# A change to a kernel

A Trainium2 kernel in raw Bass. Each change is traced through the code before it is run; then its result is given, and at the end why.

## The inputs

From the reference program:

~~~python
kernel_name = 'mk_adaln_ffn_d4_seqx_r8_f31e35'
~~~

The reference program's inputs, by name, type and shape:

~~~text
x: float32 [128, 32, 128]
cond_1024: float32 [128, 128]
L0_cond_W_router: float32 [8, 256]
L0_cond_router_bias: float32 [8]
L0_cond_s_w1: float32 [2, 256, 128]
L0_cond_s_w3: float32 [2, 256, 128]
L0_cond_s_w2: float32 [2, 128, 256]
L0_cond_r_w1: float32 [8, 128, 128]
L0_cond_r_w2: float32 [8, 128, 128]
L0_ffn_gate_w: float32 [128, 8]
L0_ffn_w1: float32 [8, 128, 512]
L0_ffn_w2: float32 [8, 512, 128]
L1_cond_Wx: float32 [128, 512]
L1_cond_Wh: float32 [128, 512]
L1_cond_b: float32 [512]
L1_ffn_w1: float32 [512, 128]
L1_ffn_conv_w: float32 [512, 1, 3]
L1_ffn_conv_b: float32 [512]
L1_ffn_w2: float32 [128, 512]
L2_cond_Wx: float32 [128, 128]
L2_cond_Wh: float32 [128, 128]
L2_cond_b: float32 [128]
L2_ffn_W1: float32 [512, 128]
L2_ffn_b1: float32 [512]
L2_ffn_W2: float32 [128, 512]
L2_ffn_b2: float32 [128]
L3_cond_W: float32 [128, 256]
L3_cond_b: float32 [128]
L3_cond_alpha: float32 [128]
L3_ffn_W_r: float32 [128, 128]
L3_ffn_W_k: float32 [128, 128]
L3_ffn_W_v: float32 [128, 128]
L3_ffn_mu_r: float32 [128]
L3_ffn_mu_k: float32 [128]
~~~

## The kernel

This version passes the check below. Parts that the changes do not touch are left out, as marked.

~~~python
from contextlib import ExitStack
import concourse.bass as bass
from concourse import mybir
F32 = mybir.dt.float32
BF16 = mybir.dt.bfloat16
F32R = mybir.dt.float32r
U32 = mybir.dt.uint32
ALU = mybir.AluOpType
ACT = mybir.ActivationFunctionType
X = mybir.AxisListType.X
N, T, C = 128, 32, 128
P = 128
TOK = N * T
NTILE = TOK // P
SEQ_TILE = P // T
E = 8
BANK = 512
HS_TILES = 4
CHUNK = 512
NCHUNK = TOK // CHUNK
TILES_CHUNK = CHUNK // P
CAP = 2 * T // E
H0 = 512
HT = H0 // P
SLOT_TILE = SEQ_TILE * E * CAP
SLOT_E = SEQ_TILE * CAP
GROUPS = 4
TILES_GROUP = NTILE // GROUPS
SLOT_GE = TILES_GROUP * SLOT_E
# ... lines 30 to 32 left out
def ds(start, size):
    return bass.ds(start, size)
def build_program(nc, t, out):
# ... lines 36 to 38 left out
    def sem(name):
        return ctx.enter_context(nc.semaphore(name))
    with ctx:
        pe, act, dve, pool, sp = nc.tensor, nc.scalar, nc.vector, nc.gpsimd, nc.sync
        bank = [ctx.enter_context(nc.psum_tensor(f"bank{i}", [P, BANK], F32)) for i in range(8)]
        xT = sb("xT", [P, TOK])
# ... lines 45 to 48 left out
        ident = sb("ident", [P, P])
# ... lines 50 to 69 left out
        with ExitStack() as layer0:
# ... lines 71 to 220 left out
            th = [sb0(f"th{k}", [P, CHUNK]) for k in range(2)]
            pb = [sb0(f"pb{k}", [P, CHUNK]) for k in range(2)]
            gl = [in_x1(f"gl{k}", k * CHUNK, CHUNK) for k in range(2)]
            hidden = [sb0(f"hidden{k}", [P, CHUNK]) for k in range(3)]
# ... lines 225 to 239 left out
            ctok_low0 = sb0("ctok_low0", [P, CHUNK], F32R)
# ... lines 241 to 246 left out
            hidden_hl = [[sbb(f"hidden{u}_{k}", [P, CHUNK], F32R) for k in ("high", "low")] for u in range(3)]
            x_hl = [[sbb(f"x{par}_{k}", [P, CHUNK], F32R) for k in ("high", "low")] for par in range(2)]
            s_split, s_whi, s_xs = sem("s_split"), sem("s_whi"), sem("s_xs")
            def split(hl, src, done, count):
                high, low = hl
                dve.tensor_copy(high[:, :], src).then_inc(done, 1)
                dve.wait_ge(done, count)
                return dve.tensor_tensor(low[:, :], src, high[:, :].bitcast(F32), ALU.subtract).then_inc(done, 1)
# ... lines 255 to 264 stand in the diff
                pe.matmul(dst, wh[:, cols], vl[:, :], start=False, stop=False)
                return pe.matmul(dst, wl[:, cols], vh[:, :], start=False, stop=stop)
            s_ab, s_th, s_p, s_q = sem("s_ab"), sem("s_th"), sem("s_p"), sem("s_q")
            s_r, s_gelu, s_gg = sem("s_r"), sem("s_gelu"), sem("s_gg")
            s_hi, s_lo, s_down = sem("s_hi"), sem("s_lo"), sem("s_down")
            s_gr, s_acc, s_tr, s_ct, s_sc, s_sce = ([sem("s_gr0"), sem("s_gr1")], sem("s_acc"), sem("s_tr"), sem("s_ct"),
                                                    sem("s_sc"), sem("s_sce"))
            NSH, NRO = HS_TILES, E
            UNITS = [u for j in range(NSH) for u in (("sh", j), ("ro", 2 * j), ("ro", 2 * j + 1))]
            NUNITS, LEAD_B = len(UNITS), 3
            ab_bank, r_bank, acc_bank = [(bank[0], bank[1]), (bank[2], bank[3])], bank[4:6], bank[6:8]
            def first_products(c, par, unit, last=False):
                kind, j = unit
                cols = slice(j * P, (j + 1) * P)
                if unit == UNITS[0]:
                    pe.wait_ge(s_xs, 2 * c + 2)
                if kind == "sh":
                    k = c * NSH + j
                    for b, w in zip(ab_bank[j % 2], (sw1_hl, sw3_hl)):
                        if b is ab_bank[j % 2][0] and not (below(c, 1) and j < 2):
                            pe.wait_ge(s_q, k - 1)
                        product(b[:, :], w, cols, x_hl[par], True, True).then_inc(s_ab, 1)
                else:
                    k = c * NRO + j
                    if not (below(c, 1) and j < 2):
                        pe.wait_ge(s_gelu if below(c, 1) else s_gg, k - 1)
                    product(r_bank[j % 2][:, :], rw1_hl, cols, x_hl[par], True, True).then_inc(s_r, 1)
            def hidden_free(c, u):
                if not (below(c, 1) and u < 3):
                    dve.wait_ge(s_lo, c * NUNITS + (u - 2))
            def hidden_high(c, u, unit):
                kind, j = unit
                if kind == "sh":
                    act.wait_ge(s_q, c * NSH + j + 1)
                else:
                    act.wait_ge(s_gg, c * NRO + j + 1)
# ... lines 301 to 311 stand in the diff
                                   ALU.subtract).then_inc(s_lo, 1)
            def second_product(c, par, u, unit):
                kind, j = unit
                if u == 0 and not (below(c, 2)):
                    pe.wait_ge(s_sce, c - 1)
                pe.wait_ge(s_lo, c * NUNITS + (u + 1))
                product(acc_bank[par][:, :], sw2_hl if kind == "sh" else rw2_hl, slice(j * P, (j + 1) * P),
                        hidden_hl[u % 3], u == 0, u == NUNITS - 1).then_inc(s_down, 1)
            def chunk_transposes(c, par):
                pe.wait_ge(s_acc, c + 1)
                for i in range(TILES_CHUNK):
                    mm = pe.transpose(acc_bank[par][:, i * P:(i + 1) * P], cst[:, i * P:(i + 1) * P], ident[:, :])
                mm.then_inc(s_tr, 1)
            def chunk_scores(c, par, last=False):
                if not last:
                    pe.wait_ge(s_ct, c + 1)
                dst = bank[5] if last else acc_bank[par]
                for i in range(TILES_CHUNK):
                    mm = pe.matmul(dst[:, i * E:(i + 1) * E], cst[:, i * P:(i + 1) * P], gate_w[:, :],
                                   start=True, stop=True)
                mm.then_inc(s_sc, 1)
            def chunk_evacuate(c, par):
                act.wait_ge(s_down, (c + 1) * NUNITS)
                if not (below(c, 1)):
                    act.wait_ge(s_sc, c)
                act.copy(cst[:, :], acc_bank[par][:, :]).then_inc(s_acc, 1)
            def chunk_store_tokens(c, par):
                dve.wait_ge(s_tr, c + 1)
                dve.tensor_copy(ctok[:, ds(c * TILES_CHUNK, TILES_CHUNK), :].rearrange("p i k -> p (i k)"),
                                acc_bank[par][:, :]).then_inc(s_ct, 1)
            def chunk_store_scores(c, par, last=False):
                src = bank[5] if last else acc_bank[par]
# ... lines 344 to 346 left out
            def load_gate_rows(c, par):
                sp.wait_ge(s_gg, (c - 1) * NRO)
# ... lines 349 to 353 left out
            def shared_on_vector(c, u, j):
# ... lines 355 to 361 left out
                dve.tensor_tensor(hidden[u % 3][:, :], pb[j % 2][:, :], ab_bank[j % 2][1][:, :], ALU.mult).then_inc(s_q, 1)
            def routed_gelu(c, j):
                act.wait_ge(s_r, c * NRO + j + 1)
                act.activation(r_bank[j % 2][:, :], r_bank[j % 2][:, :], ACT.Gelu).then_inc(s_gelu, 1)
            def routed_gated(c, par, j, u):
                dve.wait_ge(s_gelu, c * NRO + j + 1)
                dve.tensor_tensor(hidden[u % 3][:, :].rearrange("p (i k) -> p i k", k=P),
                                  r_bank[j % 2][:, :].rearrange("p (i k) -> p i k", k=P),
                                  gate_rows[par][:, :, j, :], ALU.mult).then_inc(s_gg, 1)
            CHOICE_CHUNK, LAST_GATHER = 5, (8, 9, 10, 11)
            def chunk(c, par, last=False):
                n = len(UNITS)
                units = UNITS
                for u in range(n):
# ... lines 376 to 379 left out
                    if c == CHOICE_CHUNK + 1 and u == 0:
# ... lines 381 to 383 left out
                    elif not last:
# ... lines 385 to 391 left out
                    if c == CHOICE_CHUNK and u == 7:
# ... lines 393 to 396 left out
                    if last and u in LAST_GATHER:
                        if u == LAST_GATHER[0]:
                            pe.wait_ge(s_q, NCHUNK * NSH)
                        gather_product(LAST_GATHER.index(u))
                for u, (kind, j) in enumerate(units):
                    if kind == "sh":
                        k = c * NSH + j
# ... lines 404 to 414 stand in the diff
                    if u == 3 and not last:
                        x_high(c + 1, 1 - par)
# ... lines 417 to 422 stand in the diff
                if last:
                    hidden_high(c, n - 1, units[n - 1])
                    for q in range(3):
                        gather_copy(q, (0,), act, s_gx)
                for u in range(n):
                    hidden_low(c, u)
                    if u == 6 and not last:
                        x_low(c + 1, 1 - par)
# ... lines 431 to 446 stand in the diff
                        chunk_store_scores(0, 0)
                    if u == (10 if last else 9):
                        chunk_store_scores(c - 1, 1 - par)
                    if c == CHOICE_CHUNK - 1 and u == 10:
                        choice_scores(0)
                    if c == CHOICE_CHUNK and u == 3:
                        choice_probs(0)
                    if last and u in (1, 2):
# ... lines 455 to 462 stand in the diff
                        choice_tables(0, None, (3,))
# ... lines 464 to 473 stand in the diff
                    load_gate_rows(c + 1, 1 - par)
                if c == 2:
                    sp.wait_ge(s_gtc, 3)
                    sp.dma_start(g_dram[192:256, :], gatesT[0:64, 0, :]).then_inc(s_ga, 16)
                    sp.wait_ge(s_ga, 48)
                if c == CHOICE_CHUNK:
                    choice_store(0)
                if c == CHOICE_CHUNK + 1:
# ... lines 482 to 486 left out
            def load_expert(c):
                sp.dma_start(w1[:, ds(c, 1), :], t["f_w1"][:, ds(c, 1), :]).then_inc(s_wffn, 16)
                sp.dma_start(w2[:, ds(c, 1), :, :], t["f_w2"][:, ds(c, 1), :, :]).then_inc(s_wffn, 16)
            s_sel, s_l2, s_l2m, s_lg, s_exp = sem("s_sel"), sem("s_l2"), sem("s_l2m"), sem("s_lg"), sem("s_exp")
            s_da, s_gb, s_gt, s_gtc, s_ga = sem("s_da"), sem("s_gb"), sem("s_gt"), sem("s_gtc"), sem("s_ga")
# ... lines 492 to 497 left out
            V_RO0, V_RO1 = 2 * NSH, 2 * NSH + NRO
            PART0, PART1, PART2 = (0, 8, 4, 5, 31), (8, 24, 4, 5, 78), (24, 32, 3, 2, 109)
            first_r = bank[0:2]
            s_warm = sem("s_warm")
            def split_moe(k):
                hl, w = MOE[k]
                act.wait_ge(s_wmoe[k], 16)
                if hl is sw2_hl:
                    act.mul(w[:, :], w[:, :], 1.0 / 16.0).then_inc(s_sw2, 1)
                    act.wait_ge(s_sw2, 1)
                act.copy(hl[0][:, :], w[:, :]).then_inc(s_whi, 1)
            def split_moe_low(k, half=None):
# ... lines 510 to 513 left out
                ins = pool.tensor_tensor(hl[1][:, cols], w[:, cols], hl[0][:, cols].bitcast(F32), ALU.subtract)
                ins.then_inc(s_split, 1)
            def logits(lo, hi):
                for i in range(lo, hi):
                    mm = pe.matmul(ps_logit[:, i * E:(i + 1) * E], xT[:, i * P:(i + 1) * P], wr_x[:, :],
                                   start=False, stop=True, skip_group_check=True)
                return mm
            def gate_columns(j):
                if j >= 2:
                    pe.wait_ge(s_gg, j - 1)
                for i in range(TILES_CHUNK):
                    mm = pe.transpose(bank[2 + j % 2][:, i * P:(i + 1) * P], gates[:, i, j:j + 1].to_broadcast([P, P]),
                                      ident[:, :])
                mm.then_inc(s_gb, 1)
# ... lines 528 to 532 left out
            def first_shared():
                for k, (b, (wh, wl)) in enumerate(zip(ab_bank[0], (sw1_hl, sw3_hl))):
                    pe.wait_ge(s_whi, k + 1)
                    pe.matmul(b[:, :], wh[:, 0:P], x_hl[0][0][:, :], start=True, stop=False)
                    if k == 0:
                        pe.wait_ge(s_xs, 2)
                    pe.matmul(b[:, :], wh[:, 0:P], x_hl[0][1][:, :], start=False, stop=False)
            def first_shared_low():
                for k, (b, (wh, wl)) in enumerate(zip(ab_bank[0], (sw1_hl, sw3_hl))):
                    pe.wait_ge(s_split, k + 1)
                    pe.matmul(b[:, :], wl[:, 0:P], x_hl[0][0][:, :], start=False, stop=True).then_inc(s_ab, 1)
# ... lines 544 to 706 left out
            def part_views(part):
                lo, hi, b, _, _ = part
# ... lines 709 to 715 left out
            def route_bias(part):
                lo, hi = part[0:2]
# ... lines 718 to 741 left out
            def route_chosen(part):
                lo, hi = part[0:2]
# ... lines 744 to 747 left out
            def route_share(part):
                lo, hi = part[0:2]
# ... lines 750 to 756 left out
            def route_gates(part):
                lo, hi = part[0:2]
# ... lines 759 to 781 left out
            def first_chunks_dve():
# ... lines 783 to 831 left out
                for j in range(NRO):
# ... lines 833 to 835 left out
                    routed_gated(1, 1, j, V_RO1 + j)
                    if j == 0:
                        dve.wait_ge(s_gg, NRO)
# ... lines 839 to 853 left out
            def first_low(v):
                pool.wait_ge(s_hi, v + 1)
                pool.tensor_tensor(hidden_hl[v % 3][1][:, :], hidden[v % 3][:, :], hidden_hl[v % 3][0][:, :].bitcast(F32),
                                   ALU.subtract).then_inc(s_lo, 1)
            def first_chunks_pool():
# ... lines 859 to 864 left out
                x_low(1, 1)
                first_low(2)
                first_low(3)
                for v in range(4, 2 * NUNITS):
# ... lines 869 to 876 stand in the diff
                sp.wait_ge(s_gtc, 1)
                sp.dma_start(g_dram[32:64, :], gatesT[0:32, 0, :]).then_inc(s_ga, 16)
                sp.wait_ge(s_ga, 16)
# ... lines 880 to 885 left out
            s_dc, s_ac, s_pc, s_vc = sem("s_dc"), sem("s_ac"), sem("s_pc"), sem("s_vc")
            s_sr, s_srt, s_slots = sem("s_sr"), sem("s_srt"), sem("s_slots")
# ... lines 888 to 890 left out
            def dve_c(ins):
                step_c[0] += 1
                ins.then_inc(s_dc, 1)
# ... lines 894 to 896 left out
            def choice_scores(h):
# ... lines 898 to 900 left out
                dve_c(dve.tensor_tensor(sc, sc, mx.to_broadcast([P, HALF, E]), ALU.subtract))
# ... lines 902 to 911 left out
            def choice_transpose(h, dst):
                pe.wait_ge(s_dc, h * TABLES + PROBS)
                pe.transpose(dst[:, 0:P], tiles_of(sel, h).rearrange("p i e -> p (i e)"), ident[:, :]).then_inc(s_pc, 1)
            def choice_tables(h, src, sequences=range(SEQ_TILE)):
# ... lines 916 to 918 left out
                for b in sequences:
                    seq = probT[:, h, b * T:(b + 1) * T]
# ... lines 921 to 938 left out
            def slots_transpose(h, dst):
                pe.wait_ge(s_sr, 32 * (h + 1))
                for k in range(2):
                    mm = pe.transpose(dst[:, k * NTILE:(k + 1) * NTILE], slot_rows[h][k][:, :], ident[0:NTILE, 0:NTILE])
                mm.then_inc(s_srt, 1)
# ... lines 944 to 948 left out
            HALF_TILES = 4
            h_bank, y_bank, m_bank = bank[0:4], bank[4:6], bank[6:8]
            LEAD = 3
# ... lines 952 to 957 stand in the diff
            ctok_hl0 = [(in_x1("ctok0_high", 0, 512, F32R)[:, :], in_x1("ctok0_low", 512, 512, F32R)[:, :]),
                        (in_x1("ctok1_high", 1536, 512, F32R)[:, :], ctok_low0[:, :])]
            xin_parts = [[nc.alloc_sbuf_tensor_at(f"xin{half}_{part_name}", [P, E * SLOT_GE], F32R,
                                                  offset=at_big + 4 * (2 * half + k) * E * SLOT_GE)[:, :]
                          for k, part_name in enumerate(("high", "low"))] for half in range(2)]
# ... lines 963 to 983 left out
            def tokens_high(eng, g, par):
                k = 2 * g + par
                if g >= 2:
                    eng.wait_ge(s_ga2, 2 * k - 2)
                eng.wait_ge(s_cs, 2 * k)
                cast = eng.copy if eng is act else eng.tensor_copy
                cast(tokens(g, par)[0], half_tokens(g, par)).then_inc(s_cs, 1)
            def tokens_low(g, par):
                k = 2 * g + par
                high, low = tokens(g, par)
                dve.wait_ge(s_cs, 2 * k + 1)
                if g >= 2:
                    dve.wait_ge(s_ga2, 2 * k - 2)
                dve.tensor_tensor(low, half_tokens(g, par), high.bitcast(F32), ALU.subtract).then_inc(s_cs, 1)
            def gather_banks(q):
                return m_bank if q >= 4 else bank[2:4] if q % 2 else bank[0:2]
            def gather_product(q):
# ... lines 1001 to 1004 left out
                if free > 0:
                    pe.wait_ge(s_gx, free)
                    pe.wait_ge(s_gxl, min(free, 4))
                for i in range(2):
                    tile = 2 * b + i
                    slots = slice(tile * SLOT_TILE, (tile + 1) * SLOT_TILE)
                    for half, dst in zip(tokens(g, par), gather_banks(q)):
                        mm = pe.matmul(dst[:, i * SLOT_TILE:(i + 1) * SLOT_TILE], half[:, tile * C:(tile + 1) * C],
                                       chosen(g, par)[:, slots], start=True, stop=True)
                mm.then_inc(s_ga2, 1)
            def gather_copy(q, parts, eng, done):
                g, par, b = q // 4, (q // 2) % 2, q % 2
                eng.wait_ge(s_ga2, q + 1)
                at = (par * HALF_TILES + 2 * b) * SLOT_E
                cast = eng.copy if eng is act else eng.tensor_copy
                for k in parts:
                    dst = xin(g, k).rearrange("p (e s) -> p e s", e=E)[:, :, at:at + 2 * SLOT_E]
                    cp = cast(dst.rearrange("p e (i s) -> p e i s", i=2),
                              gather_banks(q)[k][:, :].rearrange("p (i e s) -> p e i s", i=2, e=E))
                cp.then_inc(done, 1)
            def expert_split(k):
                e = k % E
                if k >= 2:
                    dve.wait_ge(s_h, 2 * k - 2)
                high, low = w1_hl[e % 2]
                dve.tensor_copy(high[:, :], w1[:, e, :]).then_inc(s_es, 1)
                dve.wait_ge(s_es, 2 * k + 1)
                dve.tensor_tensor(low[:, :], w1[:, e, :], high[:, :].bitcast(F32), ALU.subtract).then_inc(s_es, 1)
            def expert_up(w):
# ... lines 1034 to 1043 left out
                for i in range(2):
                    ht = 2 * b + i
                    mm = product(h_bank[w % 4][:, i * SLOT_GE:(i + 1) * SLOT_GE], w1_hl[e % 2],
                                 slice(ht * P, (ht + 1) * P), x_parts, True, True)
                mm.then_inc(s_h, 1)
            def expert_down(w):
                e, b = (w % U2) // 2, w % 2
                pe.wait_ge(s_hg, w + 1)
                if b == 0 and w >= 4:
                    pe.wait_ge(s_ye, w // 2 - 1)
                for i in range(2):
                    ht = 2 * b + i
                    mm = pe.matmul(y_bank[e % 2][:, 0:SLOT_GE], w2[:, e, ht, :], hb[w % 4][:, i * SLOT_GE:(i + 1) * SLOT_GE],
                                   start=(ht == 0), stop=(ht == HT - 1))
                mm.then_inc(s_y2, 1)
# ... lines 1059 to 1077 left out
            yT = sb0("yT", [P, TILES_GROUP, E, SLOT_E])
            ysl = sb0("ysl", [P, 2 * TILES_GROUP, P])
            scat = sb0("scat", [P, 2 * TILES_GROUP, P])
            yflat = yT[:, :, :, :].rearrange("p i e k -> p (i e k)")
            slot_flat = slot_cols[:, :, :].rearrange("p a b -> p (a b)")
            GATHER_AFTER = {5: 0, 7: 1, 9: 2, 11: 3}
            def slots_turn(g, h):
                for b in range(2):
                    n = 4 * g + 2 * h + b
                    if h == 0 and b == 0:
                        pe.wait_ge(s_ye, g * E + E // 2)
                        if g == 0:
                            pe.wait_ge(s_sum, MEANS)
                        if g == 1:
                            pe.wait_ge(s_slots, 2)
                        if g < GROUPS - 1:
                            pe.wait_ge(s_gx, 4 * (g + 2))
                        elif g:
                            pe.wait_ge(s_res, 2 * g)
                    elif h == 1:
                        pe.wait_ge(s_ye, (g + 1) * E)
                        pe.wait_ge(s_yl, n - 1)
                    for i in range(4):
                        block = 2 * (4 * b + i) + h
                        mm = pe.transpose(m_bank[b][:, i * P:(i + 1) * P], yflat[:, block * P:(block + 1) * P], ident[:, :])
                    mm.then_inc(s_yt, 1)
            def slots_out(g, h):
                for b in range(2):
                    act.wait_ge(s_yt, 4 * g + 2 * h + b + 1)
                    if g and h == 0 and b == 0:
                        act.wait_ge(s_so, 2 * g)
                    dst = ysl[:, 8 * b:8 * b + 8, :].rearrange("p (i h) k -> p i h k", h=2)[:, :, h, :]
                    act.copy(dst, m_bank[b][:, :].rearrange("p (i k) -> p i k", k=P)).then_inc(s_yl, 1)
            def scatter(g, b):
                pe.wait_ge(s_yl, 4 * g + 3 + b)
                pe.wait_ge(s_st, 2 * g + b + 1)
                for i in range(4):
                    tile = 4 * b + i
                    for h in range(2):
# ... lines 1117 to 1124 stand in the diff
                                  m_bank[b][:, :].rearrange("p (n t) -> p n t", t=T)[:, :, t0:t1], ALU.add
                                  ).then_inc(s_res, 1)
            def scatter_tables(g, blocks):
                for k in blocks:
                    if k == 0 and g:
                        dve.wait_ge(s_so, 2 * g)
                    col = g * (2 * TILES_GROUP) + k
                    ins = dve.tensor_scalar(scat[:, k, :], iota_tok[:, :], slot_flat[:, col:col + 1],
                                            slot_flat[:, col + 2 * NTILE:col + 2 * NTILE + 1], ALU.is_equal, ALU.mult)
                    if k % E == E - 1:
                        ins.then_inc(s_st, 1)
            def output_copy(g, e):
                dve.wait_ge(s_y2, g * U2 + 2 * e + 2)
                if g and e == 0:
                    dve.wait_ge(s_yt, 4 * g - 2)
                if g and e == E // 2:
                    dve.wait_ge(s_yt, 4 * g)
                dve.tensor_copy(yT[:, :, e, :], y_bank[e % 2][:, 0:SLOT_GE].rearrange("p (i k) -> p i k", k=SLOT_E)
                                ).then_inc(s_ye, 1)
            def group_sp(g):
                if g == 0:
                    sp.wait_ge(s_down, NCHUNK * NUNITS)
                if g < GROUPS - 1:
# ... lines 1148 to 1154 left out
            def group_pe(g):
                for u in range(U2):
                    w = g * U2 + u
                    if w + LEAD < GROUPS * U2:
# ... lines 1159 to 1161 left out
                    if g == 0 and u == 4:
                        pe.wait_ge(s_ye, 1)
                        choice_transpose(1, y_bank[0][:, SLOT_GE:SLOT_GE + P])
# ... lines 1165 to 1167 left out
                    if g and u == 0:
                        slots_turn(g - 1, 1)
                    if g and u == 2:
                        scatter(g - 1, 0)
                        scatter(g - 1, 1)
                    if g == 0 and u == 1:
                        slots_transpose(0, m_bank[0])
                    if g < GROUPS - 1 and u in GATHER_AFTER:
# ... lines 1176 to 1179 left out
                        if g and q % 4 == 0:
                            pe.wait_ge(s_res, 2 * g)
                        gather_product(q)
                    if g == 0 and u == 12:
                        pe.wait_ge(s_gx, 8)
                        weight_total(m_bank[1][:, 0:4])
# ... lines 1186 to 1193 stand in the diff
                    act.wait_ge(s_h, w + 1)
                    if w >= 4:
                        act.wait_ge(s_y2, w - 3)
                    act.activation(hb[w % 4][:, :], h_bank[w % 4][:, :], ACT.Gelu).then_inc(s_hg, 1)
                    if g == 0 and u == 1:
                        choice_exp(1)
                    if g < GROUPS - 1 and u in (2, 6):
# ... lines 1201 to 1217 stand in the diff
                        if e in (1, 3):
# ... lines 1219 to 1227 stand in the diff
                        choice_probs(1)
                        slots_copy(0, m_bank[0])
                    if g == 0 and e == 2:
                        choice_tables(1, y_bank[0][:, SLOT_GE:SLOT_GE + P], (0, 1))
                    if g == 0 and e == 3:
                        choice_tables(1, None, (2, 3))
# ... lines 1234 to 1236 left out
                    if g == 0 and e == 6:
                        weight_means(m_bank[1][:, 0:4])
                    if g == 1 and e == 6:
                        slots_copy(1, m_bank[0])
            for eng in (pe, dve):
                eng.wait_ge(s_down, NCHUNK * NUNITS)
# ... lines 1243 to 1245 left out
            for g in range(GROUPS):
                group_sp(g)
                group_pe(g)
                group_act(g)
                group_dve(g)
                if g == 0:
                    prepare_weights()
# ... lines 1253 to 1264 stand in the diff
                residual(GROUPS - 1, b, FIRST_STEPS, T)
        with ExitStack() as layers:
            def sb1(name, shape, dt=F32):
                return layers.enter_context(nc.sbuf_tensor(name, shape, dt))
            NPAIR = T // 2
            gates_t, tc = sb1("gates_t", [P, 5, N]), sb1("tc", [P, N])
            products, hL = sb1("products", [P, 2, N]), sb1("hL", [P, 2, N])
            mx1, m1, sc1 = sb1("mx1", [P, T]), sb1("m1", [P, T]), sb1("sc1", [P, T])
            mx2, m2, sc2, m2w = sb1("mx2", [P, T]), sb1("m2", [P, T]), sb1("sc2", [P, T]), sb1("m2w", [P, T])
# ... lines 1274 to 1281 left out
            h3 = sb1("h3", [P, T + 1, N])
# ... lines 1283 to 1292 left out
            c_init = sem("c_init")
            c_gh, c_tg, c_products, c_cell, c_tc, c_hL = (sem(f"c_{n}") for n in (
                "gh", "tg", "products", "cell", "tc", "hL"))
            c_hn, c_mx1, c_m1, c_sc1, c_v1, c_qT, c_q1T = (sem(f"c_{n}") for n in (
                "hn", "mx1", "m1", "sc1", "v1", "qT", "q1T"))
            c_taps, c_conv, c_th, c_hs, c_mx2, c_m2, c_sc2 = (sem(f"c_{n}") for n in (
                "taps", "conv", "th", "hs", "mx2", "m2", "sc2"))
            c_v2, c_q2, c_q2n, c_q2T, c_y, c_ys, c_yT, c_x2 = (sem(f"c_{n}") for n in (
                "v2", "q2", "q2n", "q2T", "y", "ys", "yT", "x2"))
            c_rnn, c_h2, c_h2hi, c_h2lo, c_down, c_x3 = (sem(f"c_{n}") for n in (
                "rnn", "h2", "h2hi", "h2lo", "down", "x3"))
            c_up, c_g2 = [sem("c_up0"), sem("c_up1")], [sem("c_g20"), sem("c_g21")]
            c_leak, c_g3, c_p3, c_pre3, c_h3, c_diff, c_xr, c_xk = (sem(f"c_{n}") for n in (
                "leak", "g3", "p3", "pre3", "h3", "diff", "xr", "xk"))
            c_rk, c_tr, c_kr, c_kk, c_v, c_o1, c_out, s_out = (sem(f"c_{n}") for n in (
# ... lines 1308 to 1320 left out
            def last(v):
# ... lines 1322 to 1328 left out
            def bank_up(v, half):
                return bank[3] if v < PAIRS or (v == PAIRS and half == 0) else bank[(0, 1, 2)[2 * (v - PAIRS) + half - 1]]
# ... lines 1331 to 1336 left out
            def dve_init():
                dve.wait_ge(s_h, U2 * GROUPS)
                dve.wait_ge(s_es, 2 * GROUPS * E)
# ... lines 1340 to 1342 left out
            def act_init():
                act.wait_ge(s_h, U2 * GROUPS)
                act.copy(h2[:, 3, :], condT[:, :]).then_inc(c_init, 1)
                act.copy(ident_bf[:, :], ident[:, :]).then_inc(c_init, 1)
            def pool_init():
                pool.wait_ge(s_h, U2 * GROUPS)
                pool.memset(xr[:, 0, 0:1], 0.0).then_inc(c_init, 1)
                pool.memset(xk[:, 0, 0:1], 0.0).then_inc(c_init, 1)
            def gate_bias(t):
                if has(t):
                    if t:
                        pe.wait_ge(c_tg, t)
                    pe.matmul(ps_gates[:, :], lstm_bias[:, :], sel_lstm[:, :], start=True, stop=False,
# ... lines 1356 to 1361 stand in the diff
                        pe.matmul(ps_gates[:, q * N:(q + 1) * N], lstm_wx[:, q * P:(q + 1) * P], x1[:, t, :],
                                  start=False, stop=False, skip_group_check=True)
            def gate_h(t):
                if has(t):
                    if t:
                        pe.wait_ge(c_hL, t)
                    for q in range(4):
# ... lines 1369 to 1374 stand in the diff
                    if t >= 2:
                        pe.wait_ge(c_q1T, t // 2)
                    pe.transpose(ps_hn[:, t % 2, :], hL[:, t % 2, :], ident[:, :]).then_inc(c_hn, 1)
            def turn_q1(t):
                if has(t):
                    pe.wait_ge(c_v1, 2 * (t // 2) + 2)
                    pe.transpose(ps_qT[:, t % 2, :], v1[:, t % 2, :], ident[:, :]).then_inc(c_qT, 1)
            def up_tap(t, j):
                k = 3 * t + j
                if has(t) and 1 <= k < 3 * T - 1:
# ... lines 1385 to 1390 left out
            def turn_q2(t):
                if has(t):
# ... lines 1393 to 1397 left out
                    for f in range(HT):
                        mm = pe.transpose(ps_q2T[:, f * P:(f + 1) * P], q2[:, (t // 2) % 2, t % 2, f * P:(f + 1) * P],
                                          ident_bf[:, :])
                    mm.then_inc(c_q2n, 1)
            def down1(t):
                if has(t):
# ... lines 1404 to 1406 left out
                    for f in range(HT):
                        mm = pe.matmul(ps_y, q2T[:, t % 2, f, :], ffn1_w2[:, f, :], start=(f == 0), stop=(f == HT - 1))
                    mm.then_inc(c_y, 1)
            def turn_y(t):
                if has(t):
                    pe.wait_ge(c_ys, t + 1)
                    pe.transpose(ps_yT, ys[:, t % 2, :], ident[:, :]).then_inc(c_yT, 1)
# ... lines 1414 to 1420 left out
            def up2(v, half):
                if has_block(v):
# ... lines 1423 to 1428 left out
                    else:
                        pe.wait_ge(c_h2, last(v) + 1)
                        if v == PAIRS and half == 0:
                            pe.wait_ge(c_x3, v)
                        elif v == PAIRS:
                            pe.wait_ge(c_tg, T)
                        else:
                            pe.wait_ge(c_conv, 3 * T - 2)
                    for i in range(2):
                        f = 2 * half + i
                        w, dst = ffn2_w1[:, f * P:(f + 1) * P], bank_up(v, half)[:, i * width(v) * N:(i + 1) * width(v) * N]
                        if v < PAIRS:
                            pe.matmul(dst, w, h2_high[:, :, :].rearrange("p s n -> p (s n)"), start=True, stop=False)
                            mm = pe.matmul(dst, w, h2_low[:, :, :].rearrange("p s n -> p (s n)"), start=False, stop=True)
                        else:
                            mm = pe.matmul(dst, w.bitcast(F32), h2[:, last(v) % 4, :], start=True, stop=True)
                    mm.then_inc(c_up[half], 1)
            def down2(v):
                if has_block(v):
                    pe.wait_ge(c_g2[0], v + 1)
                    pe.wait_ge(c_g2[1], v + 1)
                    for f in range(HT):
                        mm = pe.matmul(bank_down(v), ffn2_w2[:, f, :], part(g2[:, f, :, :], v),
# ... lines 1452 to 1635 left out
            def quantise_hs(p):
                if has_pair(p):
# ... lines 1638 to 1640 left out
                    dve.tensor_scalar(q2[:, p % 2, :, :], v2[:, :, :], MAGIC, 127.0, ALU.subtract, ALU.min).then_inc(c_q2, 1)
# ... lines 1642 to 1659 left out
            def shift_diff(v):
                if has_block(v):
                    dve.wait_ge(c_h3, last(v) + 1)
# ... lines 1663 to 1665 left out
                    dve.tensor_tensor(part(diff, v), steps(h3, v, 1), steps(h3, v), ALU.subtract).then_inc(c_diff, 1)
            def mix(v, dst, mu, done):
                if has_block(v):
# ... lines 1669 to 1671 left out
                    dve.scalar_tensor_tensor(part(dst, v), part(diff, v), mu[:, 0:1], steps(h3, v),
                                             ALU.mult, ALU.add).then_inc(done, 1)
# ... lines 1674 to 1684 left out
            def split_h2(p):
                if has_pair(p):
                    src = h2[:, 2 * (p % 2):2 * (p % 2) + 2, :]
                    pool.wait_ge(c_h2, 2 * p + 2)
                    if p:
                        pool.wait_ge(c_up[1], p)
                    pool.tensor_copy(h2_high[:, :, :], src).then_inc(c_h2hi, 1)
                    pool.wait_ge(c_h2hi, p + 1)
# ... lines 1693 to 1699 stand in the diff
            TURNS = 17
            def pe_program():
                ready(pe)
                for q in range(TURNS):
# ... lines 1704 to 1953 left out
                tanh_r(16)
                square_k(16)
            def dve_program():
# ... lines 1957 to 1967 stand in the diff
                    inverse_h(q - 3)
                    gate_products(2 * (q - 2))
                    result(q - 11)
                    new_cell(2 * (q - 2))
                    conv_next(2 * (q - 4) + 1)
# ... lines 1973 to 1978 stand in the diff
                    max_hs(q - 5)
                    conv_last(2 * (q - 4) + 1)
                    step_hs(q - 5)
                    gate_products(2 * (q - 2) + 1)
                    inverse_hs(q - 5)
                    new_cell(2 * (q - 2) + 1)
                    conv_next(2 * (q - 3))
# ... lines 1986 to 1991 stand in the diff
                    max_h(q - 2)
                    quantise_hs(q - 5)
                    gated3(2 * (q - 8) + 1)
# ... lines 1995 to 2194 left out
~~~

## The check

Each version is built for the chip and then run in the instruction-level simulator with its race detector on. The run must end, and the outputs must be finite and agree with the reference within bounds. A version can fail by a data race, a semaphore race, a deadlock, NaN or inf, wrong values, a read of memory that it has not written, or a refusal by the build. The simulator fills memory that was never written with NaN and refuses most reads of bytes that still belong to an earlier tile.

## Change 1, to the kernel above

~~~diff
--- before.py
+++ after.py
@@ -255,10 +255,13 @@
             def x_high(c, par):
                 act.wait_ge(s_r, (c - 1) * NRO)
                 act.copy(x_hl[par][0][:, :], xT[:, ds(c * CHUNK, CHUNK)]).then_inc(s_xs, 1)
-            def x_low(c, par):
+            def x_low(c, par, half=None):
                 pool.wait_ge(s_xs, 2 * c + 1)
-                pool.tensor_tensor(x_hl[par][1][:, :], xT[:, ds(c * CHUNK, CHUNK)], x_hl[par][0][:, :].bitcast(F32),
-                                   ALU.subtract).then_inc(s_xs, 1)
+                a, n = (0, CHUNK) if half is None else (half * CHUNK // 2, CHUNK // 2)
+                ins = pool.tensor_tensor(x_hl[par][1][:, a:a + n], xT[:, ds(c * CHUNK + a, n)],
+                                         x_hl[par][0][:, a:a + n].bitcast(F32), ALU.subtract)
+                if half != 0:
+                    ins.then_inc(s_xs, 1)
             def product(dst, w_hl, cols, v_hl, start, stop):
                 (wh, wl), (vh, vl) = w_hl, v_hl
                 pe.matmul(dst, wh[:, cols], vh[:, :], start=start, stop=False)
@@ -301,11 +304,14 @@
                 if not (below(c, 1) and u < 3):
                     act.wait_ge(s_down, c * NUNITS + (u - 2))
                 act.copy(hidden_hl[u % 3][0][:, :], hidden[u % 3][:, :]).then_inc(s_hi, 1)
-            def hidden_high_beside(c):
-                dve.wait_ge(s_q, c * NSH + 1)
-                dve.wait_ge(s_hi, c * NUNITS)
-                dve.wait_ge(s_down, c * NUNITS - 2)
-                dve.tensor_copy(hidden_hl[0][0][:, :], hidden[0][:, :]).then_inc(s_hi, 1)
+            def hidden_high_beside(c, u):
+                if u == 0:
+                    dve.wait_ge(s_q, c * NSH + 1)
+                else:
+                    dve.wait_ge(s_gg, c * NRO + 1)
+                dve.wait_ge(s_hi, c * NUNITS + u)
+                dve.wait_ge(s_down, c * NUNITS + u - 2)
+                dve.tensor_copy(hidden_hl[u][0][:, :], hidden[u][:, :]).then_inc(s_hi, 1)
             def hidden_low(c, u):
                 pool.wait_ge(s_hi, c * NUNITS + (u + 1))
                 pool.tensor_tensor(hidden_hl[u % 3][1][:, :], hidden[u % 3][:, :], hidden_hl[u % 3][0][:, :].bitcast(F32),
@@ -404,11 +410,11 @@
                         act.wait_ge(s_ab, 2 * k + 1)
                         act.wait_ge(s_p, k - 1)
                         act.activation(th[j % 2][:, :], ab_bank[j % 2][0][:, :], ACT.Tanh, scale=0.5).then_inc(s_th, 1)
-                    else:
+                    elif not (c == CHOICE_CHUNK and u == 1):
                         routed_gelu(c, j)
                     if u == 0:
                         hidden_high(c - 1, n - 1, UNITS[n - 1])
-                    elif not (c == CHOICE_CHUNK and u == 1 or last and u == n - 1):
+                    elif not (c == CHOICE_CHUNK and u in (1, 2) or last and u == n - 1):
                         hidden_high(c, u - 1, units[u - 1])
                     if u == 2:
                         chunk_evacuate(c - 1, 1 - par)
@@ -417,6 +423,7 @@
                     if c == 3 and u == 0:
                         store_turned(acc_bank[par][0:64, 0:P], 2)
                     if c == CHOICE_CHUNK and u == 0:
+                        routed_gelu(c, 0)
                         choice_exp(0)
                     if last and u == n - 2:
                         hidden_high(c, n - 2, units[n - 2])
@@ -431,16 +438,15 @@
                 for u, (kind, j) in enumerate(units):
                     if kind == "sh":
                         shared_on_vector(c, u, j)
-                        if c == CHOICE_CHUNK and u == 0:
-                            hidden_high_beside(c)
                     else:
                         if j == 0:
                             dve.wait_ge(s_gr[par], 16 * (c // 2) if par == 0 else 16 * ((c // 2) + 1))
                         hidden_free(c, u)
                         routed_gated(c, par, j, u)
+                    if c == CHOICE_CHUNK and u < 2:
+                        hidden_high_beside(c, u)
                     if last and u == 6:
                         tokens_high(dve, 0, 1)
-                        tokens_low(0, 1)
                     if u == 6:
                         chunk_store_tokens(c - 1, 1 - par)
                     if c == 2 and u == 0:
@@ -455,8 +461,8 @@
                         gather_onehot(0, u - 1)
                     if last and u == 3:
                         tokens_high(dve, 0, 0)
-                    if last and u == 5:
-                        tokens_low(0, 0)
+                    if last and u in (5, 8):
+                        tokens_low(0, u // 8)
                     if c == CHOICE_CHUNK and u >= 9:
                         choice_tables(0, acc_bank[1 - par][:, P:2 * P], (u - 9,))
                     if c == CHOICE_CHUNK + 1 and u == 1:
@@ -464,10 +470,11 @@
                     if c == CHOICE_CHUNK + 1 and u == 4:
                         choice_rows(0)
                 if last:
-                    gather_copy(0, (1,), dve, s_gxl)
+                    for q in range(2):
+                        gather_copy(q, (1,), dve, s_gxl)
                     dve.wait_ge(s_wffn, 32 * E)
                     expert_split(0)
-                    for q in range(1, 4):
+                    for q in range(2, 4):
                         gather_copy(q, (1,), dve, s_gxl)
                     expert_split(1)
                 if not last:
@@ -869,8 +876,8 @@
                     first_low(v)
                     if v in (7, 9):
                         split_moe_low(4, v // 9)
-                    if v == V_RO1 - 3:
-                        x_low(2, 0)
+                    if v in (V_RO1 - 3, V_RO1 + 2):
+                        x_low(2, 0, v // V_RO1)
             def first_chunks_sp():
                 load_expert(0)
                 load_expert(1)
@@ -952,6 +959,7 @@
             U2 = 2 * E
             s_ld, s_oh, s_cs, s_ga2, s_gx = [sem("s_ld0"), sem("s_ld1")], sem("s_oh"), sem("s_cs"), sem("s_ga2"), sem("s_gx")
             s_res, s_es, s_gxl = sem("s_res"), sem("s_es"), sem("s_gxl")
+            s_yl1, s_rest = sem("s_yl1"), sem("s_rest")
             s_h, s_hg, s_y2, s_y, s_ye, s_yt, s_yl, s_st, s_so = (sem(n) for n in (
                 "s_h", "s_hg", "s_y2", "s_y", "s_ye", "s_yt", "s_yl", "s_st", "s_so"))
             onehot0 = [in_x1(f"onehot0{par}", 2048 + par * 1024, 1024, F32R)[:, :] for par in range(2)]
@@ -1117,8 +1125,44 @@
                         mm = pe.matmul(m_bank[b][:, i * P:(i + 1) * P], ysl[:, 2 * tile + h, :], scat[:, 2 * tile + h, :],
                                        start=(h == 0), stop=(h == 1))
                 mm.then_inc(s_so, 1)
+            def scatter_early(b):
+                g = GROUPS - 1
+                pe.wait_ge(s_yl, 4 * g + b + 1)
+                pe.wait_ge(s_st, 2 * g + b + 1)
+                for i in range(4):
+                    tile = 4 * b + i
+                    pe.matmul(m_bank[b][:, i * P:(i + 1) * P], ysl[:, 2 * tile, :], scat[:, 2 * tile, :],
+                              start=(i == 0), stop=False, skip_group_check=True)
+            def scatter_late(b, t0, t1, done):
+                if t0 == 0:
+                    pe.wait_ge(s_yl if b == 0 else s_yl1, 4 * GROUPS - 1 if b == 0 else 1)
+                for i in range(4):
+                    tile = 4 * b + i
+                    mm = pe.matmul(m_bank[b][:, i * P:(i + 1) * P].rearrange("p (n t) -> p n t", t=T)[:, :, t0:t1],
+                                   ysl[:, 2 * tile + 1, :],
+                                   scat[:, 2 * tile + 1, :].rearrange("p (n t) -> p n t", t=T)[:, :, t0:t1],
+                                   start=False, stop=(t1 == T), skip_group_check=True)
+                mm.then_inc(done, 1)
+            def slots_turn_late():
+                g = GROUPS - 1
+                pe.wait_ge(s_hg, GROUPS * U2)
+                pe.wait_ge(s_ye, GROUPS * E)
+                for b in range(2):
+                    for i in range(4):
+                        block = 2 * (4 * b + i) + 1
+                        mm = pe.transpose(h_bank[b][:, i * P:(i + 1) * P], yflat[:, block * P:(block + 1) * P], ident[:, :])
+                    mm.then_inc(s_yt, 1)
+            def slots_out_late(b):
+                eng, done = ((act, s_yl), (dve, s_yl1))[b]
+                eng.wait_ge(s_yt, 4 * GROUPS - 1 + b)
+                dst = ysl[:, 8 * b:8 * b + 8, :].rearrange("p (i h) k -> p i h k", h=2)[:, :, 1, :]
+                cast = eng.copy if eng is act else eng.tensor_copy
+                cast(dst, h_bank[b][:, :].rearrange("p (i k) -> p i k", k=P)).then_inc(done, 1)
             def residual(g, b, t0=0, t1=T):
-                dve.wait_ge(s_so, 2 * g + b + 1)
+                if g == GROUPS - 1 and t0:
+                    dve.wait_ge(s_rest, b + 1)
+                else:
+                    dve.wait_ge(s_so, 2 * g + b + 1)
                 n0 = g * (TILES_GROUP * SEQ_TILE) + b * 16
                 dve.tensor_tensor(x1[:, t0:t1, n0:n0 + 16].rearrange("p t n -> p n t"),
                                   xT[:, n0 * T:(n0 + 16) * T].rearrange("p (n t) -> p n t", t=T)[:, :, t0:t1],
@@ -1186,8 +1230,10 @@
                     if g == 1 and u == 12:
                         pe.wait_ge(s_gx, 12)
                         slots_transpose(1, m_bank[0])
-                    if u == 14:
+                    if u == (10 if g == GROUPS - 1 else 14):
                         slots_turn(g, 0)
+                    if g == GROUPS - 1 and u in (13, 14):
+                        scatter_early(u - 13)
             def group_act(g):
                 for u in range(U2):
                     w = g * U2 + u
@@ -1201,17 +1247,22 @@
                         tokens_high(act, g + 1, u // 4)
                     if g and u == 3:
                         slots_out(g - 1, 1)
+                    if g == GROUPS - 1 and u == 12:
+                        slots_out(g, 0)
                     if g < GROUPS - 1 and u - LEAD in GATHER_AFTER:
                         gather_copy(4 * (g + 1) + GATHER_AFTER[u - LEAD], (0, 1), act, s_gx)
                 if g == 0:
                     act.wait_ge(s_sum, MEANS)
-                slots_out(g, 0)
+                if g < GROUPS - 1:
+                    slots_out(g, 0)
             def group_dve(g):
                 for e in range(E):
                     k = g * E + e
                     if k == 0:
                         expert_split(2)
                     if g and e == 1:
+                        if k + 3 < GROUPS * E:
+                            expert_split(k + 3)
                         residual(g - 1, 0)
                         residual(g - 1, 1)
                     if g < GROUPS - 1:
@@ -1219,9 +1270,10 @@
                             tokens_low(g + 1, e // 2)
                         if e in (2, 4):
                             gather_onehot(g + 1, e // 2 - 1)
-                    if e >= 4:
-                        scatter_tables(g, range(4 * (e - 4), 4 * (e - 3)))
-                    if k + 3 < GROUPS * E:
+                    tables_at = 2 if g == GROUPS - 1 else 4
+                    if tables_at <= e < tables_at + 4:
+                        scatter_tables(g, range(4 * (e - tables_at), 4 * (e - tables_at + 1)))
+                    if k + 3 < GROUPS * E and not (g and e == 1):
                         expert_split(k + 3)
                     output_copy(g, e)
                     if g == 0 and e == 0:
@@ -1253,12 +1305,12 @@
                 if g == GROUPS - 2:
                     for k in range(3):
                         load_tap(k)
-            slots_turn(GROUPS - 1, 1)
-            slots_out(GROUPS - 1, 1)
+            FIRST_STEPS = 4
+            slots_turn_late()
             for b in range(2):
-                scatter(GROUPS - 1, b)
+                slots_out_late(b)
+                scatter_late(b, 0, FIRST_STEPS, s_so)
             PREPARED = step_p[0]
-            FIRST_STEPS = 4
             def residual_first(b):
                 residual(GROUPS - 1, b, 0, FIRST_STEPS)
             def residual_rest(b):
@@ -1356,6 +1408,8 @@
                               skip_group_check=True)
             def gate_x(t):
                 if has(t):
+                    if t == 0:
+                        pe.wait_ge(s_res, 2 * GROUPS)
                     if t == FIRST_STEPS:
                         all_steps(pe)
                     for q in range(4):
@@ -1369,6 +1423,8 @@
                         mm = pe.matmul(ps_gates[:, q * N:(q + 1) * N], lstm_wh[:, q * P:(q + 1) * P],
                                        hL[:, (t - 1) % 2, :], start=False, stop=True, skip_group_check=True)
                     mm.then_inc(c_gh, 1)
+                    if t < 2:
+                        scatter_late(t, FIRST_STEPS, T, s_rest)
             def turn_h(t):
                 if has(t):
                     pe.wait_ge(c_hL, t + 1)
@@ -1693,7 +1749,8 @@
                     pool.tensor_tensor(h2_low[:, :, :], src, h2_high[:, :, :].bitcast(F32), ALU.subtract).then_inc(c_h2lo, 1)
             def ready(eng):
                 eng.wait_ge(s_prep, PREPARED)
-                eng.wait_ge(s_res, 2 * GROUPS)
+                if eng is not pe:
+                    eng.wait_ge(s_res, 2 * GROUPS)
                 eng.wait_ge(c_init, INITS)
             def all_steps(eng):
                 eng.wait_ge(s_res, 2 * GROUPS + 2)
@@ -1957,11 +2014,10 @@
                 dve_init()
                 residual_first(0)
                 residual_first(1)
-                residual_rest(0)
-                residual_rest(1)
                 ready(dve)
-                all_steps(dve)
                 for q in range(TURNS):
+                    if q == 3:
+                        all_steps(dve)
                     leaked3(2 * (q - 9) + 1)
                     new_x3(q - 8)
                     silu(q - 5)
@@ -1973,6 +2029,8 @@
                     shift_diff(q - 9)
                     new_x2(2 * (q - 6))
                     new_h(2 * (q - 2))
+                    if q == 2:
+                        residual_rest(0)
                     gated3(2 * (q - 8))
                     conv_here(2 * (q - 4) + 1)
                     leaked3(2 * (q - 8))
@@ -1986,6 +2044,8 @@
                     new_x2(2 * (q - 6) + 1)
                     mix(q - 9, xk, mu_k, c_xk)
                     new_h(2 * (q - 2) + 1)
+                    if q == 2:
+                        residual_rest(1)
                     mix(q - 9, xr, mu_r, c_xr)
                     gated_value(q - 10)
                     conv_here(2 * (q - 3))
~~~

### Trace

1. The hunks in order.
- `x_low`: gains `half`; only half 1 or None increments `s_xs`.
- `hidden_high_beside(c, u)`: VectorE now casts u = 0 and u = 1; `s_q`, `s_gg`, `s_hi`, `s_down`.
- ScalarE chunk loop: at c = 5, `routed_gelu(5, 0)` moves before `choice_exp(0)`; `hidden_high(5, 1)` is dropped.
- VectorE chunk loop: beside casts at u < 2; `tokens_low(0, 1)` moves from u = 6 to u = 8; `s_cs`.
- Last chunk: `gather_copy(1, (1,))` moves ahead of `expert_split(0)`.
- `first_chunks_pool`: `x_low(2, 0)` in two halves.
- New `s_yl1`, `s_rest`; `scatter_early`, `scatter_late`, `slots_turn_late`, `slots_out_late`; `m_bank` = banks 6, 7, `h_bank[0:2]` = banks 0, 1.
- `residual`: the rest of group 3 waits on `s_rest`.
- Group 3: `slots_turn(3, 0)` at u = 10, `slots_out(3, 0)` at u = 12, `scatter_early` at u = 13, 14, tables from e = 2; `expert_split` reordered at e = 1.
- Tail: `scatter_late(b, 0, 4, s_so)`; the `s_res` wait of TensorE moves to `gate_x(0)`; `scatter_late(t, 4, 32, s_rest)` in `gate_h`; `residual_rest` and `all_steps(dve)` move into the turn loop.

2. `x_low` halves. V_RO1 = 8 + 8 = 16, so v = 13 gives half 0 (no increment) and v = 18 gives half 1 (one increment). The total of `s_xs` is unchanged and reaches 6 at v = 18. Can 6 arrive while columns 0:256 are unwritten? Both halves run on GpSimd over the same partitions, where each core is strict FIFO and completion needs all eight cores' writes drained. The reader `pe.wait_ge(s_xs, 6)` is therefore behind both. The TensorE order of the first chunks is left out.

3. `s_hi` at c = 5, base 60. ScalarE's `hidden_high(4, 11)` makes 60. Beside u = 0 waits 60 and makes 61. Beside u = 1 waits `s_hi` ≥ 61, `s_gg` ≥ 41 (`routed_gated(5, j=0)`), `s_down` ≥ 59, and makes 62. ScalarE's next cast is `hidden_high(5, 2)` at u = 3, making 63, with waits `s_gg` ≥ 42 and `s_down` ≥ 60. Can it increment before the VectorE cast? `s_gg` = 42 comes from `routed_gated(j=1)`, which follows the beside cast on VectorE's strict FIFO queue. The passing chain for u = 0 had this form, and here `s_gg` ≥ 42 is the edge that keeps 62 before 63.

4. The moved gelu waits `s_r` ≥ 41. The first products run LEAD_B = 3 units ahead and need nothing from `choice_exp(0)`. The `s_gelu` order stays j = 0, 1. `s_cs`: high(0,0) at u = 3 gives 1, low at u = 5 (5 // 8 = 0) gives 2, high(0,1) at u = 6 gives 3, low at u = 8 gives 4. The count sequence holds. The `s_gxl` order stays q = 0, 1, 2, 3.

5. `slots_turn(3, 0)` at TensorE u = 10 waits `s_ye` ≥ 28 and `s_res` ≥ 6. `output_copy(3, 3)` needs `s_y2` ≥ 56 (w = 55, u = 7). The residuals of group 2 sit at e = 1. No cycle arises. ScalarE at u = 12 follows gelu(60), whose `expert_up` was issued at u = 9, then waits `s_yt` 13, 14 and `s_so` ≥ 6, making `s_yl` 13, 14. TensorE at u = 13 already needs gelu(61), which follows. `scatter_early` waits `s_yl` 13/14, so banks 6, 7 are evacuated, and `s_st` 7/8, from tables at e = 3 and e = 5 that precede `output_copy(3, 5)`. `scatter_tables` waits `s_so` ≥ 6 before rewriting `scat`. These waits all resolve.

6. Accumulation. `start=(i == 0)` clears the written-bits of the whole bank; i = 1..3 write disjoint columns with clear bits and overwrite, the idiom the Trainium skill's PSUM page gives. The late matmuls add on set bits, provided no `start=True` matmul or transpose reaches banks 6, 7 in between. `slots_turn_late` uses banks 0, 1, free after `s_hg` ≥ 64, and makes `s_yt` 15, 16. `slots_out_late` makes `s_yl` 15 and `s_yl1` 1, matching the waits in `scatter_late`. The banks of `ps_gates` and the other layer-1 views are left out.

7. First part of the tail. `scatter_late(0, 0, 4)` makes `s_so` 7 and b = 1 makes 8. `residual_first(0)` waits 7, reads columns t 0:4 of bank 6 and makes `s_res` 7; `residual_first(1)` waits 8 and makes 8. `gate_x(0)` waits `s_res` ≥ 8, and `gate_h(0)` follows it, so `scatter_late(0, 4, 32)` writes bank 6 only after both reads completed. No bank conflict arises there.

8. Early `gate_bias(0)`. It now runs without `s_res` ≥ 8. It writes `ps_gates` with `start=True`; `ready(pe)` keeps `s_prep` and `c_init`. If `ps_gates` were bank 0 or 1 it could meet `slots_out_late`. TensorE has already passed `s_yl` ≥ 15 and `s_yl1` ≥ 1 in `scatter_late`, so both copies are complete. Banks 4, 5 were released by `s_ye` ≥ 32, banks 2, 3 by `s_hg` ≥ 64. Only banks 6, 7 are exposed, and the mapping is not printed.

9. Rest of the tail. `gate_h(0)` issues the scatter into bank 6 (`s_rest` 1), `gate_h(1)` into bank 7 (`s_rest` 2). At q = 2 VectorE runs `gate_products(0)`, `new_cell(0)`, `new_h(0)`, then `residual_rest(0)` waiting `s_rest` ≥ 1, already issued. `gate_h(1)` needs `c_hL` ≥ 1 from `new_h(0)`, which is earlier. `residual_rest(1)` waits `s_rest` ≥ 2 after `new_h(1)`. `s_res` reaches 9, 10, and `all_steps(pe)` at `gate_x(4)` waits 10. A cycle would need TensorE to reach `gate_x(4)` before `gate_h(1)`; `gate_bias(4)` waits `c_tg` ≥ 4, so it lies later. VectorE meets 10 at q = 3 from its own increments.

10. Readers of `x1` for t ≥ 4 and reuse of banks 6, 7. The printed VectorE steps at q ≤ 2 have indices at most 1, inside the first four steps. The residual reads `xT`, allocated in the outer scope, and `m_bank`. `scatter_late` now reads `ysl` and `scat` during layer 1. `residual_first` and `x1` are already used by `dve_program`, and `scat`/`ysl` come from `sb0`, whose scope closes before `sb1`. Could `gates_t`, `tc`, `products`, `hL` or `h2` alias them while read? `yT`, `ysl`, `scat` are among the last `sb0` allocations, after many larger buffers, while the tensors written in steps 0 and 1 are the first `sb1` allocations and take the low addresses. The `c_init` writes wait on `s_h` ≥ 64 only and already preceded the old scatter. The offsets cannot be summed from the printed lines.

11. Weighing. Every printed count agrees: `s_hi` 61..63, `s_yl` 13..15, `s_yt` 15/16, `s_so` 7/8, `s_rest` 1/2, `s_res` 8 and 10. No printed line yields a certain fault. The possible ones rest on unprinted lines: a layer-1 use of banks 6, 7 before `residual_rest`, or a buffer aliasing `ysl`/`scat`. The riskiest new access is `scatter_late(t, 4, 32)` writing banks 6, 7 after `residual_first`, closed by `pe.wait_ge(s_res, 2 * GROUPS)` in `gate_x(0)`. The forecast is a pass.

Verdict before the run: it passes the check (chance of passing: 62 in 100).

### Result

The version passed the check. It also gave the right result on a Trainium2 chip.

## Why change 1 passed

A near version failed with a data race:

~~~text
PsumBankConflict: PSUM bank conflict (core 0): Activation READ(bank5) and the earlier DVE READ(bank5) both use PSUM bank 5, partitions 0-31, and nothing orders them: the earlier instruction is DVE instruction #493 and engine Activation is only synchronized with DVE instructions through #491.
Prior Instruction I-4451 : DVE TensorCopy wait:S[s_y2]>=64 out=[dt.float32@yT_set+224:[[2048, 128], [256, 4], [1, 32]]] in=[dt.float32@bank5_set:[[512, 128], [1, 128]]]  update:S[s_ye]++1
Current Instruction I-4453 : ACT TensorCopy wait:S[s_y2]>=64 out=[dt.float32@yT_set+1248:[[2048, 128], [256, 4], [1, 32]]] in=[dt.float32@bank5_set+128:[[512, 128], [1, 128]]]  update:S[s_ye1]++1
~~~

From that version to this one:

~~~diff
--- before.py
+++ after.py
@@ -960,5 +960,5 @@
             s_ld, s_oh, s_cs, s_ga2, s_gx = [sem("s_ld0"), sem("s_ld1")], sem("s_oh"), sem("s_cs"), sem("s_ga2"), sem("s_gx")
             s_res, s_es, s_gxl = sem("s_res"), sem("s_es"), sem("s_gxl")
-            s_yl1, s_ye1, s_rest = sem("s_yl1"), sem("s_ye1"), sem("s_rest")
+            s_yl1, s_rest = sem("s_yl1"), sem("s_rest")
             s_h, s_hg, s_y2, s_y, s_ye, s_yt, s_yl, s_st, s_so = (sem(n) for n in (
                 "s_h", "s_hg", "s_y2", "s_y", "s_ye", "s_yt", "s_yl", "s_st", "s_so"))
@@ -1147,6 +1147,6 @@
                 g = GROUPS - 1
                 pe.wait_ge(s_hg, GROUPS * U2)
+                pe.wait_ge(s_ye, GROUPS * E)
                 for b in range(2):
-                    pe.wait_ge(s_ye if b == 0 else s_ye1, GROUPS * E if b == 0 else 1)
                     for i in range(4):
                         block = 2 * (4 * b + i) + 1
@@ -1159,11 +1159,4 @@
                 cast = eng.copy if eng is act else eng.tensor_copy
                 cast(dst, h_bank[b][:, :].rearrange("p (i k) -> p i k", k=P)).then_inc(done, 1)
-            def output_copy_last():
-                for eng, done, lo in ((dve, s_ye, 0), (act, s_ye1, TILES_GROUP // 2)):
-                    hi = lo + TILES_GROUP // 2
-                    eng.wait_ge(s_y2, GROUPS * U2)
-                    cast = eng.copy if eng is act else eng.tensor_copy
-                    cast(yT[:, lo:hi, E - 1, :], y_bank[(E - 1) % 2][:, lo * SLOT_E:hi * SLOT_E].rearrange(
-                        "p (i k) -> p i k", k=SLOT_E)).then_inc(done, 1)
             def residual(g, b, t0=0, t1=T):
                 if g == GROUPS - 1 and t0:
@@ -1283,8 +1276,5 @@
                     if k + 3 < GROUPS * E and not (g and e == 1):
                         expert_split(k + 3)
-                    if k + 1 < GROUPS * E:
-                        output_copy(g, e)
-                    else:
-                        output_copy_last()
+                    output_copy(g, e)
                     if g == 0 and e == 0:
                         choice_probs(1)
~~~

The rule comes from the Trainium skill's PSUM page and the message agrees: two engines may not touch one bank and quadrant at once, read against read and disjoint columns included.

The near version split the last evacuation in `output_copy_last`. VectorE copied tiles 0:4 and ScalarE tiles 4:8 of expert 7 out of `y_bank[(E - 1) % 2]`, bank 5, columns 0:128 and 128:256. Each waited only on `s_y2` ≥ 64. Those are I-4451 and I-4453: same wait, ordered after TensorE but not against each other.

This version keeps `output_copy(g, e)`, so VectorE alone reads bank 5, all 256 columns, and `slots_turn_late` waits `pe.wait_ge(s_ye, GROUPS * E)`, 32, before transposing `yflat`.

The two-engine split that survives in the tail is `slots_out_late`. It holds because ScalarE reads `h_bank[0]` and VectorE `h_bank[1]`, banks 0 and 1, waiting on `s_yt` 15 and 16 and signalling `s_yl` and `s_yl1` separately.

The other risk is `scatter_late(t, FIRST_STEPS, T, s_rest)` writing banks 6 and 7, which `residual_first` reads at other columns. `pe.wait_ge(s_res, 2 * GROUPS)` in `gate_x`, value 8, puts both reads first; dropping it was not run.

The trace in hindsight. One detail of step 10 is false: the `c_init` writes do not wait on `s_h` ≥ 64 only, since `dve_init` also has `dve.wait_ge(s_es, 2 * GROUPS * E)`, which is 64; the verdict did not turn on it. Steps 6, 7 and 9 decided it: `s_yt` 15/16, `s_so` 7/8 and `s_res` 8 and 10 recount correctly. Step 6 places the late transposes in banks 0 and 1 but never asks whether ScalarE and VectorE share a bank, the near version's fault. Steps 8, 9 and 10 rested on left-out lines: the bank of `ps_gates`, the order in `pe_program`, and a guess at allocation addresses. Step 2 left TensorE's first-chunk order open. The pass and the right chip result settle, for this version, the doubts over banks 6 and 7 and over aliasing of `ysl` and `scat`.

To carry over. When a PSUM evacuation is split between ScalarE and VectorE, check that the two parts lie in different banks or quadrants, or that one waits on the other; a shared wait on the producer and disjoint columns do not separate them.
